# A change to a kernel

A Trainium2 kernel in Tile. Each change is traced through the code before it is run; then its result is given, and at the end why.

## The inputs

From the reference program:

~~~python
kernel_name = 'mk_cond_resid_d1_seqx_r2_324d77'
_drawn_inputs = setup_inputs
def setup_inputs(seed: int=0):
    np.random.seed(seed)
    _w = jnp.asarray
    def _rec_inputs():
        import jax
        import jax.numpy as jnp
        _rk = jax.random.key(seed)
        x = 7.22e-05 + 1 * jax.random.normal(jax.random.fold_in(_rk, 1), (16, 512, 1024), jnp.float32)
        _lenS = 512 - jax.random.randint(jax.random.fold_in(_rk, 7), (16,), 0, max(1, 512 // 4) + 1, jnp.int32)
        _lenS2 = 512 - jax.random.randint(jax.random.fold_in(_rk, 8), (16,), 0, max(1, 512 // 4) + 1, jnp.int32)
        cond_2048 = jax.random.bernoulli(jax.random.fold_in(_rk, 11), 0.5063, (16, 1024)).astype(jnp.float32)
        return (x, cond_2048)
    x, cond_2048 = _rec_inputs()
    def _L0_cond_setup():
        import jax, jax.numpy as jnp
        import numpy as np
        NH = 8
        NEG = -1e+30
        key = jax.random.key(seed)
        k1, k2, k3, k4 = jax.random.split(key, 4)
        B, D, T = (4, 512, 1024)
        x = jax.random.normal(k1, (B, D, T), dtype=jnp.float32)
        mask = jax.random.randint(k2, (B, T), 0, 2).astype(jnp.float32)
        lim = float(np.sqrt(6.0 / (D + D)))
        Wq = jax.random.uniform(k3, (D, D), dtype=jnp.float32, minval=-lim, maxval=lim)
        Wo = jax.random.uniform(k4, (D, D), dtype=jnp.float32, minval=-lim, maxval=lim)
        return {'x': x, 'mask': mask, 'Wq': Wq, 'Wo': Wo}
    _L0_cond_all = _L0_cond_setup()
    _L0_cond_in = {k: v for k, v in _L0_cond_all.items() if k in ('Wq', 'Wo')}
    del _L0_cond_all
    return {'x': x, 'cond_2048': cond_2048, 'L0_cond_Wq': _L0_cond_in['Wq'], 'L0_cond_Wo': _L0_cond_in['Wo']}
def setup_inputs(seed=0):
    import zlib
    import numpy as np
    out = dict(_drawn_inputs(seed))
    spreads = {}
    factors = {}
    for name, (base, spread) in spreads.items():
        noise = np.random.default_rng([zlib.crc32(name.encode()), seed]).standard_normal(out[name].shape)
        drawn = base * np.exp(spread * noise) if base else spread * noise
        out[name] = jnp.asarray(drawn.astype(out[name].dtype))
    for name, factor in factors.items():
        out[name] = (out[name] * factor).astype(out[name].dtype)
    return out
~~~

## The kernel

This version passes the check below. Parts that the changes do not touch are left out, as marked.

~~~python
from contextlib import ExitStack, contextmanager
import numpy as np
import concourse.bacc as bacc
import concourse.bass as bass
import concourse.tile as tile
from concourse import mybir
from concourse.bass_utils import run_bass_kernel_spmd
from concourse.masks import make_identity
F32 = mybir.dt.float32
F32R = mybir.dt.float32r
F16 = mybir.dt.float16
I32 = mybir.dt.int32
AF = mybir.ActivationFunctionType
ALU = mybir.AluOpType
AX = mybir.AxisListType
PS = bass.MemoryType.PSUM
P = 128
D = 512
T = 1024
H = 8
DK = 64
NP = H // 2
DC = D // P
TB = T // P
SCALE = 0.125
NEG = -1.0e30
C = 544
CT = C - 512
CH = C // 2
CQ = C + 2
CM = C
HG = H // 2
CI = T - 512 - 3 * P - CT
NB = TB + 1
NMIN = 384
MMAX = 60.0
MMIN = 2.0 ** -13
SX = 256.0
SW = 4096.0
XMAX = 32768.0
WMAX = 16384.0
HPO = 300
class Fast:
    def __init__(self, ctx, tc, x, x_nat, mask_t, wq_t, wo_t, out):
# ... lines 45 to 47 left out
        pool = lambda name, bufs, **k: ctx.enter_context(tc.tile_pool(name=name, bufs=bufs, **k))
# ... lines 49 to 54 left out
        self.st = {}
# ... lines 56 to 60 left out
    def sb(self, shape, dt, tag, bufs=1):
        return self.one.tile(shape, dt, tag=tag, bufs=bufs, name=tag)
    def pm(self, shape):
        return self.ps_m.tile(shape, F32, tag="m", name="pm")
    def setup(self, mask_t):
        nc, const = self.nc, self.const
        B = self.B
        fixed = self.fixed = lambda name, shape, dt=F32: const.tile(shape, dt, name=name)
# ... lines 69 to 71 left out
        nc.vector.memset(self.tri, 1.0)
        nc.gpsimd.affine_select(out=self.tri, in_=self.tri, pattern=[[1, P]], compare_op=ALU.is_gt, fill=0.0,
                                base=0, channel_multiplier=-1)
        self.on16 = fixed("on16", [P, P], F16)
        nc.vector.memset(self.on16, 1.0)
        def iota(name, shape, pattern, base=0, mult=0, dt=F32):
            t = fixed(name, shape, dt)
            nc.gpsimd.iota(t, pattern=pattern, base=base, channel_multiplier=mult,
                           allow_small_or_imprecise_dtypes=True)
            return t
        self.tok = iota("tok", [P, TB], [[P, TB]], 0, 1)
# ... lines 83 to 96 left out
    def setup2(self):
# ... lines 98 to 106 left out
        for t in self.rcol + self.smcol:
            nc.gpsimd.memset(t, 0.0)
        self.big = fixed("big", [P, self.B + 2])
        self.par = fixed("par", [P, 2])
        nc.vector.tensor_tensor(self.par, self.quad[:, 0:2], self.quad[:, 2:4], ALU.add)
# ... lines 112 to 116 left out
    def load(self, name, c, half=None, after=None):
        if name not in self.w:
            self.w[name] = tuple(self.fixed("w" + name + k, [P, DC, D], F16) for k in "hl")
        cols = slice(0, D) if half is None else slice(half * D // 2, (half + 1) * D // 2)
        raw = self.sb([P, D], F32, "xa", 13)[:, cols]
        self.once(self.nc.sync.dma_start(out=raw, in_=self.src[name][c * P:(c + 1) * P, cols]), after)
        self.raw[name, c, half] = raw, cols
    def split(self, name, c, half=None):
        nc = self.nc
        raw, cols = self.raw[name, c, half]
        hi, lo = (w[:, c, cols] for w in self.w[name])
        nc.scalar.activation(hi, raw, AF.Copy, scale=SW)
        nc.vector.scalar_tensor_tensor(lo, raw, SW, hi, ALU.mult, ALU.subtract)
    def slots(self, b0, b1):
        nc = self.nc
        B = b1 - b0
        NC = B * TB
# ... lines 134 to 139 left out
        pr = self.pm([P, B, TB])
        nc.tensor.matmul(pr, lhsT=self.tri, rhs=mh, start=True, stop=False)
        for s in range(1, TB):
            nc.tensor.matmul(pr[:, :, s:], lhsT=self.on16, rhs=mh[:, :, :TB - s], start=False, stop=(s == TB - 1))
# ... lines 144 to 170 left out
    def facts(self, b0, b1):
        nc = self.nc
        B = b1 - b0
# ... lines 174 to 190 left out
        pe = self.pm([P, B])
        nc.tensor.matmul(pe, lhsT=self.on16, rhs=eh, start=True, stop=True)
        nc.vector.tensor_scalar(t, pe, float(T), None, ALU.is_equal)
        nc.vector.tensor_tensor(ok, ok, t, ALU.mult)
# ... lines 195 to 217 left out
    def behind(self, *ins):
        with ExitStack() as st:
            for i in ins:
                st.enter_context(self.tc.issue_after(i))
            yield
    def once(self, dma, after):
        if after is not None:
            self.tc.add_manual_dep(dma.ins, after.name,
                                   mybir.DependencyInfo(mybir.DependencyClass.Sync, mybir.DependencyReason.DATA),
                                   reason="other transfers come first")
    def warm(self, n):
        t = self.ps_av.tile([P, P], F32, tag="av", name="warm")
        with self.behind(self.pe):
            for _ in range(n):
                self.nc.tensor.matmul(t, lhsT=self.on16, rhs=self.on16, start=True, stop=True)
    def rows(self, idx, tile):
        n = idx.shape[0]
        with self.behind(*self.pool):
            self.pool = [self.nc.gpsimd.indirect_dma_start(out=tile[:n], out_offset=None, in_=self.x,
                                                           in_offset=bass.IndirectOffsetOnAxis(ap=idx, axis=0)).ins]
        return tile
    def gather(self, b, j):
        s = self.st[b]
        if j < 4:
            s["xa"].append(self.rows(s["idx"][:, j:j + 1], self.sb([P, D], F32, "xa", 13)))
        else:
            s["xt"] = self.rows(s["idx"][:CT, 4:5], self.sb([P, D], F32, "xt"))
    def start(self, b):
        s = self.st[b] = {"xa": [], "xx": [], "v": [], "c": [], "nm": [], "corr": [], "rd": [], "xm": []}
        s["ms2"] = self.sb([P, 2 * DC], F32, "ms2", 2)
    def load_half(self, b, k, after=None):
        c, h = k // 2, k % 2
        t = self.sb([P, T // 2], F32, *((("xm", 2), ("ub", 3), ("xi", 4), ("xi", 4))[k // 2 if b < 2 else 0]))
        self.once(self.nc.sync.dma_start(out=t, in_=self.x_nat[b, c * P:(c + 1) * P, h * T // 2:(h + 1) * T // 2]), after)
        self.st[b]["xm"].append(t)
    def sum_half(self, b, k):
        s = self.st[b]
        with self.behind(*self.exp):
            self.nc.scalar.activation(s["xm"][k], s["xm"][k], AF.Copy, accum_out=s["ms2"][:, k:k + 1])
    def xsplit(self, dst, src, scaled=False):
        nc = self.nc
        with self.tc.high_priority(offset=HPO):
            if scaled:
                nc.vector.tensor_copy(self.xh[dst], src)
                self.xs = nc.vector.tensor_tensor(self.xl[dst], src, self.xh[dst], ALU.subtract).ins
            else:
                nc.scalar.activation(self.xh[dst], src, AF.Copy, scale=SX)
                self.xs = nc.vector.scalar_tensor_tensor(self.xl[dst], src, SX, self.xh[dst], ALU.mult, ALU.subtract).ins
    def range_x(self, b, c):
        nc, s = self.nc, self.st[b]
        if c == 0:
            s["top4"] = self.sb([P, DC], F32, "top4", 2)
        nc.vector.tensor_reduce(s["top4"][:, c:c + 1], self.xh[:, c, :CM + 1], AX.X, ALU.max, apply_absolute_value=True)
        if c == DC - 1:
            nc.vector.tensor_reduce(self.big[:, b:b + 1], s["top4"], AX.X, ALU.max)
    def range_w(self, name):
        wh = self.w[name][0]
        k = self.B + "qo".index(name)
        self.nc.vector.tensor_reduce(self.big[:, k:k + 1], wh, AX.XY, ALU.max, apply_absolute_value=True)
    def ranges(self):
        nc, B = self.nc, self.B
        ok = self.sb([P, B + 2], F16, "okr")
        nc.vector.tensor_scalar(ok[:, :B], self.big[:, :B], XMAX, None, ALU.is_le)
        nc.vector.tensor_scalar(ok[:, B:], self.big[:, B:], WMAX, None, ALU.is_le)
        pe = self.pm([P, B + 2])
        nc.tensor.matmul(pe, lhsT=self.on16, rhs=ok, start=True, stop=True)
        least = self.sb([P, 1], F32, "okl")
        nc.vector.tensor_reduce(least, pe, AX.X, ALU.min)
        nc.vector.tensor_scalar(least, least, float(P), None, ALU.is_equal)
        nc.vector.tensor_scalar(self.ok, self.ok, least, None, ALU.mult)
    def xt(self, b, k):
        nc, s = self.nc, self.st[b]
        n = P if k < 4 else CT
        x = s["xa"][k] if k < 4 else s["xt"]
        if b == 0:
            pt = self.ps_s.tile([P, 2, D], F32, tag="s", name="pss")[:, 0, :DC * n].rearrange("p (c n) -> p c n", c=DC)
        else:
            pt = self.pm([P, DC, n])
        for c in range(DC):
            self.pe = nc.tensor.transpose(pt[:, c, :], x[:n, c * P:(c + 1) * P], self.ident[:n, :n]).ins
        self.last_xt = self.pe
        self.xsplit((slice(None), slice(None), slice(k * P, k * P + n)), pt)
        self.last_xs = self.xs
        if k == 4:
            ms = self.sb([P, DC], F32, "ms", 2)
            m = s["ms2"].rearrange("p (c h) -> p c h", h=2)
            with self.behind(s["at"]):
                nc.vector.tensor_tensor(ms, m[:, :, 0], m[:, :, 1], ALU.add)
            nc.vector.tensor_scalar(ms, ms, SX / T, None, ALU.mult)
            self.xsplit((slice(None), slice(None), CM), ms, True)
    def query(self, b, e, g):
        nc, s = self.nc, self.st[b]
        if e == 0 and g == 0:
            s["q"] = self.sb([P, DC, CQ], F32, "q")
        cols = slice(0, CH) if g == 0 else slice(CH, CQ)
        pq = self.pm([P, CQ - CH])[:, :cols.stop - cols.start]
        wh, wl = self.w["q"]
        k = 0
        for c in range(DC):
            for w, xx in ((wh, self.xh), (wh, self.xl), (wl, self.xh)):
                nc.tensor.matmul(pq, lhsT=w[:, c, e * P:(e + 1) * P], rhs=xx[:, c, cols],
                                 start=(k == 0), stop=(k == 3 * DC - 1))
                k += 1
        nc.scalar.activation(s["q"][:, e, cols], pq, AF.Copy, scale=1.0 / (SX * SW))
        if g:
            q = s["q"][:, e, NMIN:C]
            nc.vector.tensor_tensor(q, q, s["hr"], ALU.mult)
    def qsplit(self, b, e):
# ... lines 326 to 337 left out
        nc.sync.dma_start(out=xx[up, 3, :], in_=hl[up, 0, :])
        s["xx"].append(xx)
    def squares(self, v, dst, act=False, first=False):
        nc = self.nc
        sq = self.sb([P, H, DK], F32, "tmp", 2)[:, :v.shape[1]]
        if act:
            i = nc.scalar.activation(sq, v, AF.Square).ins
            if first:
                self.exp = [i]
        else:
            nc.vector.tensor_tensor(sq, v, v, ALU.mult)
        nc.vector.tensor_reduce(dst, sq, AX.X, ALU.add)
    def value(self, b, e):
        nc, s = self.nc, self.st[b]
        if e == 0:
            s["sd"] = self.sb([P, DC, H], F32, "sd")
        pv = self.pm([P, 4, P])
        for k in range(4):
            nc.tensor.transpose(pv[:, k, :], s["q"][:, e, k * P:(k + 1) * P], self.ident)
        v = self.sb([P, 4, P], F32, "v", 6)
        nc.scalar.copy(v, pv)
        s["v"].append(v)
        self.squares(v.rearrange("p k (h d) -> p (k h) d", h=2), s["sd"][:, e, :], e < 2 if b == 0 else e == 0, b == 0)
    def value_tail(self, b, g):
        nc, s = self.nc, self.st[b]
        if g == 0:
            s["vt"] = []
            s["sdt"] = self.sb([P, H], F32, "sdt")
        q = self.sb([P, 2, HG, CT], F32, "qt")
        nc.scalar.copy(q, s["q"][:, 2 * g:2 * g + 2, 512:C].unsqueeze(2).broadcast_to([P, 2, HG, CT]))
        pv = self.pm([P, 2, P])
        for k in range(2):
            nc.tensor.transpose(pv[:, k, :], q[:, k].rearrange("p r t -> p (r t)"), self.ident)
        v = self.sb([P, HG, DK], F32, "tmp", 2)
        split = lambda t: t.rearrange("p (k h) d -> p k h d", h=2)
        nc.vector.tensor_tensor(split(v), pv.rearrange("p k (h d) -> p k h d", h=2),
                                self.par.unsqueeze(1).unsqueeze(3).broadcast_to([P, 2, 2, DK]), ALU.mult)
        self.squares(v, s["sdt"][:, HG * g:HG * g + HG], g == (b > 0), b == 0)
        t = self.sb([P, 2, HG, DK], F32R, "vt", 3)
        nc.scalar.copy(t[:, 0], v)
        nc.vector.tensor_tensor(t[:, 1], v, t[:, 0].bitcast(F32), ALU.subtract)
        s["vt"].append(t)
    def shift(self, b, g):
        self.top(b, g)
        self.bottom(b, g)
    def top(self, b, g):
        nc, s = self.nc, self.st[b]
        hs = slice(HG * g, HG * g + HG)
        wide = self.smcol[g]
        sm = wide[:, :HG]
        nc.vector.tensor_reduce(sm.rearrange("p (e h) -> p e h", h=2),
                                s["sd"][:, 2 * g:2 * g + 2, :].rearrange("p e (k h) -> p e h k", h=2), AX.X, ALU.max)
        nc.vector.tensor_tensor(sm, sm, s["sdt"][:, hs], ALU.max)
        pt = self.pm([P, P])
        nc.tensor.transpose(pt, wide, self.ident)
        m = s["m"] = self.sb([P, 1], F32, "m", 2)
        nc.vector.tensor_reduce(m, pt, AX.X, ALU.max)
    def bottom(self, b, g):
        nc, s = self.nc, self.st[b]
        m = s["m"]
        pb = self.pm([P, HG])
        s["at"] = nc.tensor.matmul(pb, lhsT=m.broadcast_to([P, P]), rhs=self.ident[:, :HG], start=True, stop=True).ins
        nm = self.sb([P, HG + 1], F32, "nm", 4)
        nc.vector.tensor_scalar(nm[:, :HG], pb, -SCALE, None, ALU.mult)
        t = self.sb([P, HG], F32, "nq", 2)
        nc.vector.tensor_tensor(t, nm[:, :HG], self.quad, ALU.mult)
        s["top"] = nc.vector.tensor_reduce(nm[:, HG:], t, AX.X, ALU.add).ins
        okm = self.sb([P, HG], F32, "okm")
        nc.vector.tensor_scalar(okm, nm[:, :HG], -MMAX, None, ALU.is_ge)
        nc.vector.scalar_tensor_tensor(okm, nm[:, :HG], -MMIN, okm, ALU.is_le, ALU.mult)
        ok1 = self.sb([P, 1], F32, "ok1")
        nc.vector.tensor_reduce(ok1, okm, AX.X, ALU.min)
        nc.vector.tensor_tensor(self.ok[:, b:b + 1], self.ok[:, b:b + 1], ok1, ALU.mult)
        corr = self.sb([P, HG + 1], F32, "corr", 6)
        nc.scalar.activation(corr, nm, AF.Exp)
        nc.vector.tensor_scalar(corr, corr, self.npad[:, b:b + 1], None, ALU.mult)
        s["nm"].append(nm)
        s["corr"].append(corr)
    def means(self, b):
        nc, s = self.nc, self.st[b]
        s["mq"] = self.sb([P, DC], F32, "mq", 3)
        nc.vector.tensor_scalar(s["mq"], s["q"][:, :, CM], SX, None, ALU.mult)
    def scores(self, b, p, i):
        nc, s = self.nc, self.st[b]
        if "z" not in s:
            s["z"] = self.sb([P, H, 4], F32, "z", 2)
            s["zt"] = self.sb([P, 2], F32, "zt", 2)
        if i is None:
            pt = self.ps_s.tile([P, 2, 512], F32, tag="s", name="pss")
            for a in range(2):
                for g in range(2):
                    for r in range(HG):
                        xx, k = s["xx"][2 * p + r // 2], r % 2
                        nc.tensor.matmul(pt[r * CT:(r + 1) * CT, g, :CH], lhsT=xx[:, 2 * k, 512:C],
                                         rhs=xx[:, 2 * k + a, g * CH:(g + 1) * CH], start=(a == 0), stop=(a == 1))
            t = self.sb([P, C], F32, "p", 9)
            nc.scalar.activation(t.rearrange("p (g c) -> p g c", g=2), pt[:, :, :CH], AF.Exp,
                                 bias=s["nm"][p][:, HG:], scale=SCALE, accum_out=s["zt"][:, p:p + 1])
            hi = self.sb([P, C], F32R, "c", 3)
            lo = t.bitcast(F32R)
            nc.vector.tensor_copy(hi, t)
            nc.vector.tensor_tensor(lo, t, hi.bitcast(F32), ALU.subtract)
            s["pt"] = self.sb([P, 2, C], F32R, "pt")
            half = slice(0, DK), slice(DK, P)
            for k in range(2):
                nc.sync.dma_start(out=s["pt"][half[k], k, :].bitcast(F32), in_=hi[half[k]].bitcast(F32))
                nc.sync.dma_start(out=s["pt"][half[1 - k], k, :].bitcast(F32), in_=lo[half[k]].bitcast(F32))
            return None
        xx, k = s["xx"][p // 2], p % 2
        pt = self.ps_s.tile([P, 2, 512], F32, tag="s", name="pss")
        for a in range(2):
            for g in range(2):
                nc.tensor.matmul(pt[:, g, :CH], lhsT=xx[:, 2 * k, i * P:(i + 1) * P],
                                 rhs=xx[:, 2 * k + a, g * CH:(g + 1) * CH], start=(a == 0), stop=(a == 1))
        t = self.sb([P, C], F32, "p", 9)
        self.exp = [nc.scalar.activation(t.rearrange("p (g c) -> p g c", g=2), pt[:, :, :CH], AF.Exp,
                                         bias=s["nm"][p // HG][:, p % HG:p % HG + 1], scale=SCALE,
                                         accum_out=s["z"][:, p, i:i + 1]).ins]
        return t
    def attend(self, b, p, i, ps):
        nc, s = self.nc, self.st[b]
        if i == 0:
            s["pav"] = self.ps_av.tile([P, 2, 512], F32, tag="av", name="pav")
        for g in range(2):
            for k in range(2):
                cols = slice(g * CH, (g + 1) * CH)
                if i < 4:
                    nc.tensor.matmul(s["pav"][k * DK:(k + 1) * DK, g, :CH], lhsT=s["v"][p][:, i, k * DK:(k + 1) * DK],
                                     rhs=ps[k][:, cols], start=(i == 0), stop=False)
                else:
                    nc.tensor.matmul(s["pav"][:, g, :CH], lhsT=s["vt"][p // 2][:, k, p % 2 * 2:p % 2 * 2 + 2, :],
                                     rhs=s["pt"][:, p % 2, cols], start=False, stop=(k == 1))
        if i == 4:
            c = self.sb([P, C], F32, "c", 3)
            nc.scalar.copy(c.rearrange("p (g c) -> p g c", g=2), s["pav"][:, :, :CH])
            s["c"].append(c)
    def recip(self, b, p):
        self.recip_sums(b, p)
        self.recip_rows(b, p)
    def recip_sums(self, b, p):
        nc, s = self.nc, self.st[b]
        hs, g = slice(2 * p, 2 * p + 2), p // 2
        corr = s["corr"][g]
        r = self.rcol[p % 2][:, :9]
        m = r[:, :8].rearrange("p (h k) -> p h k", k=4)
        k = 9 if p % 2 == 0 else 8
        nc.vector.tensor_tensor(m, s["z"][:, hs, :], corr[:, p % 2 * 2:p % 2 * 2 + 2].unsqueeze(2).broadcast_to([P, 2, 4]), ALU.subtract)
        if k == 9:
            nc.vector.tensor_tensor(r[:, 8:], s["zt"][:, g:g + 1], corr[:, HG:], ALU.subtract)
        nc.vector.tensor_scalar(r[:, :k], r[:, :k], 1e-35, 1.0 / SX, ALU.max, ALU.mult)
        nc.vector.reciprocal(r[:, :k], r[:, :k])
        nc.vector.tensor_tensor(m, m, self.hit[:, b, :].unsqueeze(1).broadcast_to([P, 2, 4]), ALU.mult)
        if k == 9:
            nc.vector.tensor_tensor(r[:, 8:], r[:, 8:], self.hit_t[:, b:b + 1], ALU.mult)
    def recip_rows(self, b, p):
        nc, s = self.nc, self.st[b]
        g, k = p // 2, 9 if p % 2 == 0 else 8
        pt = self.pm([P, P])
        nc.tensor.transpose(pt, self.rcol[p % 2], self.ident)
        rr = self.sb([9, P], F32, "rr", 2)
        with self.tc.high_priority(offset=HPO):
            nc.vector.tensor_copy(rr[:k], pt[:k])
        rd = self.dram.tile([9, P], F32, tag="rd", name="rd")
        s["rd"].append(rd)
        nc.sync.dma_start(out=rd[:k], in_=rr[:k])
        rb = self.sb([P, C], F32, "rb", 2)
        for k in range(2):
            half = slice(k * DK, (k + 1) * DK)
            nc.sync.dma_start(out=rb[half, :512],
                              in_=rd[4 * k:4 * k + 4, :].rearrange("k t -> (k t)").unsqueeze(0).broadcast_to([DK, 512]))
            t = (2 * p + k) % HG * CT
            nc.sync.dma_start(out=rb[half, 512:], in_=s["rd"][2 * g][8:9, t:t + CT].broadcast_to([DK, CT]))
        s.setdefault("rb", {})[p] = rb
    def norm(self, b, p):
        nc, s = self.nc, self.st[b]
        group = self.group[b]
        k = b - group[0]
        o = k * CT
        if p == 0:
            s["ch"] = self.sb([P, NP, 512], F16, "ch") if b < self.B - 1 else self.xh[:, :, :512]
            s["cl"] = self.sb([P, NP, 512], F16, "cl") if b < self.B - 1 else self.xl[:, :, :512]
            if k == 0:
                s["ct"] = self.sb([P, NP, P], F16, "cth"), self.sb([P, NP, P], F16, "ctl")
            else:
                s["ct"] = self.st[b - 1]["ct"]
            th, tl = s["ct"]
# ... lines 524 to 535 left out
    def product(self, ch, cl, cols, po=None, es=range(DC)):
        nc = self.nc
        if po is None:
            po = self.pm([P, D])
        wh, wl = self.w["o"]
        for e in es:
            for k, (a, w) in enumerate(((ch, wh), (ch, wl), (cl, wh))):
                nc.tensor.matmul(po[:cols.stop - cols.start], lhsT=a[:, e, cols], rhs=w[:, e, :],
                                 start=(e == 0 and k == 0), stop=(e == DC - 1 and k == 2))
        return po
    def plus(self, x, po):
        self.nc.vector.scalar_tensor_tensor(x, po, 1.0 / (SX * SW), x, ALU.mult, ALU.add)
    def project(self, b, i, *part):
        s = self.st[b]
        po = self.product(s["ch"], s["cl"], slice(i * P, (i + 1) * P), *part)
        x = s["xa"][i]
        with self.tc.high_priority(offset=HPO):
            self.plus(x, po)
        self.scatter(s["idx"][:, i:i + 1], x)
    def late(self, b, j, tag="xi", bufs=4):
        s = self.st[b]
        idx = s["tails"][:len(self.group[b]) * CT] if j == 4 else s["idx"][:P if j < 8 else CI, j:j + 1]
        s.setdefault("xi", {})[j] = self.rows(idx, self.sb([P, D], F32, tag, bufs)), idx
    def project_tail(self, b, *part):
        nc, s = self.nc, self.st[b]
        group = self.group[b]
        n = len(group) * CT
        m = n if "ub" in s else n + len(group)
        po = self.product(*s["ct"], slice(0, m), *part)
        if m > n:
            us = self.sb([P, D], F32, "tmp", 2)
            nc.scalar.activation(us[n:m], po[n:m], AF.Copy, scale=1.0 / (SX * SW))
            self.spread(group, [us[k:k + 1, :] for k in range(n, m)])
        x, idx = s["xi"][4]
        self.plus(x[:n], po[:n])
        self.scatter(idx, x[:n])
    def project_means(self, b):
        nc = self.nc
        group = self.group[b]
        n = len(group)
        m = self.sb([P, 2, NP, n], F16, "um")
        for k, o in enumerate(group):
            mq = self.st[o]["mq"]
            nc.vector.tensor_copy(m[:, 0, :, k], mq)
            nc.vector.tensor_tensor(m[:, 1, :, k], mq, m[:, 0, :, k], ALU.subtract)
        po = self.product(m[:, 0], m[:, 1], slice(0, n))
        us = self.sb([P, D], F32, "tmp", 2)
        nc.scalar.activation(us[:n], po[:n], AF.Copy, scale=1.0 / (SX * SW))
        self.spread(group, [us[k:k + 1, :] for k in range(n)])
    def spread(self, group, rows):
        nc = self.nc
        ud = self.dram.tile([len(group), D], F32, tag="ud", name="ud")
        for k, row in enumerate(rows):
            nc.sync.dma_start(out=ud[k:k + 1, :], in_=row)
        for k, o in enumerate(group):
            ub = self.st[o]["ub"] = self.sb([P, D], F32, "ub", 3)
            nc.sync.dma_start(out=ub, in_=ud[k:k + 1, :].broadcast_to([P, D]))
    def rest(self, b, j):
        x, idx = self.st[b]["xi"][j]
        n = idx.shape[0]
        self.nc.vector.tensor_tensor(x[:n], x[:n], self.st[b]["ub"][:n], ALU.add)
        self.scatter(idx, x[:n])
    def scatter(self, idx, x):
        i = self.nc.gpsimd.indirect_dma_start(out=self.out, out_offset=bass.IndirectOffsetOnAxis(ap=idx, axis=0),
                                              in_=x, in_offset=None).ins
        self.tc.declare_no_dep(i, group="scatter", reason="the slots of all batches are different rows")
        self.tc.add_to_no_dep_group("scatter", i)
        self.scatters.append(i)
        self.pool = [i]
    def last(self, b, todo):
        for f in todo:
            f()
        s = self.st[b]
        self.recip(b, 3)
        pos = []
        for i in range(2):
            t = self.ps_s.tile([P, 2, D], F32, tag="s", name="pss")
            pos += [t[:, k, :] for k in range(2)]
        pos.append(self.pm([P, D]))
        for i in range(4):
            self.product(s["ch"], s["cl"], slice(i * P, (i + 1) * P), pos[i], range(3))
        self.norm(b, 3)
        tails = slice(0, len(self.group[b]) * CT)
        self.product(*s["ct"], tails, pos[4], range(1))
        for i in range(4):
            if i == 2:
                self.product(*s["ct"], tails, pos[4], range(1, 3))
            self.project(b, i, pos[i], range(3, DC))
        self.project_tail(b, pos[4], range(3, DC))
    def run(self, flag):
        B = self.B
        L = lambda f, *a: lambda: f(*a)
        S = [(p, i) for p in range(NP) for i in range(4)]
        S.insert(2, (0, None))
        S.insert(13, (1, None))
        N = len(S)
        def xt(n):
            return [(0.45, L(self.xt, n, c)) for c in range(4)] + [(0.25, L(self.xt, n, 4))]
        def query(n, e, g):
            u = [(1.37, L(self.query, n, e, g))]
            return u + [(0, L(self.qsplit, n, e))] if g else u
        def value(n, e):
            return [(0.45, L(self.value, n, e))]
        def project(o, *i):
            return [(2.6, L(self.project, o, k)) for k in i]
        self.group = {}
        ends = list(range(B - 3, -1, -3))[::-1] + [B - 1]
        tails, rests = {}, {}
        for i, e in enumerate(ends):
            g = list(range(ends[i - 1] + 1 if i else 0, e + 1))
            for k, b in enumerate(g):
                self.group[b] = g
                rests.setdefault(min(e + 1 + k, B - 1), []).append(b)
            tails[e + 1] = e
        for b in range(2):
            self.start(b)
        for c in range(DC):
            self.load("q", c, 0)
        self.slots(0, 2)
        self.warm(36)
        self.index(0)
        for j in range(5):
            self.gather(0, j)
        for k in range(2 * DC):
            self.load_half(0, k)
        for k in range(2 * DC):
            self.sum_half(0, k)
        with self.behind(self.st[0]["at"]):
            for c in range(DC):
                self.split("q", c, 0)
            self.setup2()
        self.warm(60)
        for k in range(3):
            self.xt(0, k)
            self.warm(8)
        for c in range(DC):
            self.load("q", c, 1, self.pe)
        def index1():
            with self.behind(self.last_xs):
                self.index(1)
            for j in range(5):
                self.gather(1, j)
        def shift0():
            with self.tc.high_priority(offset=HPO):
                self.shift(0, 0)
        first = query(0, 0, 0) + xt(0)[3:] + [(0, L(self.facts, 0, 2))] + query(0, 1, 0) + query(0, 0, 1)
        first += [(0, index1)] + value(0, 0) + query(0, 1, 1)[:1]
        first += [(0, L(self.split, "q", c, 1)) for c in range(DC)]
        first += [(0, lambda k=k: self.load_half(1, k, self.last_xt)) for k in range(2 * DC)]
        first += value(0, 1) + [(0, L(self.value_tail, 0, 0))] + query(0, 2, 0) + query(0, 2, 1)[:1]
        first += [(0, L(self.sum_half, 1, k)) for k in range(3)] + [(0, shift0)]
        for _, f in first:
            f()
        with self.behind(self.st[0]["top"]):
            for _, f in query(0, 1, 1)[1:] + query(0, 2, 1)[1:]:
                f()
        begin = [(1.5, lambda: None)] + query(0, 3, 0) + value(0, 2) + query(0, 3, 1) + value(0, 3)
        begin += [(0.3, L(self.value_tail, 0, 1)), (0, L(self.means, 0))]
        begin += [(0, L(self.load, "o", c)) for c in range(DC)]
        begin += [(0, L(self.range_x, 0, c)) for c in range(DC)] + [(0, L(self.range_w, "q"))]
        groups = [(g, min(h, B)) for g, h in ((2, 4), (4, 8), (8, 12), (12, 16)) if g < B]
        todo, ready, whole = [], [], []
        for b in range(B + 1):
            o, n = b - 1, b + 1
            if b == B:
                self.last(o, todo)
                break
            free, early, late = {}, ([], []), []
            if b >= 1:
                early = [(0, L(self.recip_sums, o, 3))], [(0.1, L(self.recip_rows, o, 3))]
                late = [(0, L(self.norm, o, 3))]
            if n < B:
                ahead = 4
                if b in tails:
                    free[0] = [L(self.late, o, 4)]
                    late += [(2.6, L(self.project_tail, o))]
                    ahead = 3
                for x in rests.get(b, []):
                    for j in range(5, 9):
                        if j < 5 + ahead:
                            free.setdefault(0, []).append(L(self.late, x, j))
                        else:
                            late.append((0, L(self.late, x, j)))
                        late.append((0, L(self.rest, x, j)))
            P_ = (lambda *i: project(o, *i)) if b else (lambda *i: [])
            tp, bt = [(0.1, L(self.top, b, 1))], [(0.1, L(self.bottom, b, 1))]
            if n < B:
                m = xt(n)[:1] + early[0] + xt(n)[1:3] + early[1] + xt(n)[3:] + tp + query(n, 0, 0) + query(n, 0, 1) + bt + value(n, 0)
                m += query(n, 1, 0) + late + P_(0) + query(n, 1, 1) + P_(1)
                m += [(0, L(self.range_x, n, c)) for c in range(DC)]
                r = P_(2) + value(n, 1) + [(0.25, L(self.value_tail, n, 0))] + query(n, 2, 0) + query(n, 2, 1)
                r += query(n, 3, 0) + [(0.1, L(self.top, n, 0))] + value(n, 2) + query(n, 3, 1)
                r += [(0.1, L(self.bottom, n, 0))] + P_(3) + value(n, 3)
                r += [(0.25, L(self.value_tail, n, 1)), (0, L(self.means, n))]
                if b + 2 < B:
                    m += [(0.5, L(self.index, b + 2))]
                    for j in range(5):
                        r.insert(2 * j + 1, (0, L(self.gather, b + 2, j)))
                if b == 0:
                    for c in range(DC):
                        r.insert(1 + 3 * c, (0, L(self.split, "o", c)))
                m += r
            else:
                places = [("xi", 4), ("xa", 13)]
                come = [[(0, L(self.late, x, j, *places[k % 2])) for j in range(5, 9)] for k, x in enumerate(rests[b])]
                leave = [[(0, L(self.rest, x, j)) for j in range(5, 9)] for x in rests[b]]
                free[0] = [f for _, f in come[0]]
                free[3] = [L(self.late, b, 4, "xa", 13)] + [f for _, f in come[1]]
                m = early[0] + early[1] + tp + bt + [(2.6, L(self.project_means, b))] + late + leave[0] + P_(0, 1)
                for c, l in zip(come[2:] + [[]], leave[1:]):
                    m += c + l
                m += P_(2, 3)
            for g in groups:
                if b == g[0] - 1:
                    m.insert(7, (0.1, L(self.facts, *g)))
                if b == g[0] - 2:
                    m.insert(7 if b == 0 else 0, (0.1, L(self.slots, *g)))
            if b == 1:
                m.append((0, L(self.range_w, "o")))
            if b == B - 1:
                m.append((0.1, self.ranges))
            if b == 0:
                m = begin + m
            if b + 2 < B:
                self.start(b + 2)
                for k in range(2 * DC):
                    at = 3 * k // 2 + (0 if b else 4)
                    free.setdefault(at, []).append(L(self.load_half, b + 2, k))
                    free.setdefault(at + 3, []).append(L(self.sum_half, b + 2, k))
            if b == 0:
                for k in range(3, 2 * DC):
                    free.setdefault(k // 2, []).append(L(self.sum_half, 1, k))
            total = sum(c for c, _ in m)
            done, pos = 0.0, 0
            for st, (p, i) in enumerate(S):
                for f in free.get(st, []):
                    f()
                if i is None:
                    self.scores(b, p, None)
                else:
                    ps = [self.scores(b, 2 * p, i)]
                    if i == 2 and whole:
                        whole.pop()()
                    ps.append(self.scores(b, 2 * p + 1, i))
                goal = total * (st + 1) / N
                fill = []
                while pos < len(m) and (done + m[pos][0] / 2 <= goal or st == N - 1):
                    fill.append(m[pos])
                    done += m[pos][0]
                    pos += 1
                big = st >= 4 and [c >= 1 for c, _ in fill if c > 0.1][:1] == [True]
                fill = [f for _, f in fill]
                now = []
                if i in (0, 2):
                    ready, todo = todo, []
                elif i in (1, 3):
                    now, ready = ready, []
                for f in fill + now if big else now + fill:
                    f()
                if i is not None:
                    todo.append(L(self.attend, b, p, i, ps))
                if i == 3:
                    (whole if p < 3 else todo).append(L(self.attend, b, p, 4, None))
                    if p < 3:
                        free.setdefault(st + 2, []).append(L(self.recip_sums, b, p))
                        free.setdefault(st + 3, []).append(L(self.recip_rows, b, p))
                        free.setdefault(st + 5, []).append(L(self.norm, b, p))
            self.st.pop(b - 4, None)
        bad = self.const.tile([1, 1], F32, name="bad")
        self.nc.vector.tensor_reduce(bad, self.ok[0:1, :], AX.X, ALU.add)
        self.nc.vector.tensor_scalar(flag, bad, -1.0, float(B), ALU.mult, ALU.add)
def general_batch(tc, pools, consts, b, x, mask, out):
    nc = tc.nc
    big, wrk, small, ps_s, ps_t, ps_o = pools
    ident, wq, wo = consts
    bs = bass.ds(b, 1)
    xt = big.tile([P, TB, D], F32, name="g_xt")
    nc.sync.dma_start(out=xt, in_=x[bs].rearrange("o (j p) d -> p (o j) d", p=P))
    cm = big.tile([P, T], F32, name="g_cm")
    nc.scalar.dma_start(out=cm, in_=mask[bs].broadcast_to([P, T]))
    rm = small.tile([P, TB], F32, name="g_rm")
    with nc.allow_non_contiguous_dma(reason="mask by token"):
        nc.scalar.dma_start(out=rm, in_=mask[bs].rearrange("o (j p) -> p (o j)", p=P))
    neg = big.tile([P, T], F32, name="g_neg")
    nc.vector.tensor_scalar(neg, cm, -1.0, -NEG, ALU.add, ALU.mult)
    xT = big.tile([P, DC, T], F32, name="g_xT")
    for c in range(DC):
        for g in range(2):
            pt = ps_t.tile([P, 4, P], F32, name="g_pt")
            for k in range(4):
                nc.tensor.transpose(pt[:, k, :], xt[:, 4 * g + k, c * P:(c + 1) * P], ident)
            nc.vector.tensor_copy(xT[:, c, g * 512:(g + 1) * 512], pt.rearrange("p k t -> p (k t)"))
    qT = big.tile([P, DC, T], F32, name="g_qT")
    for e in range(DC):
        for g in range(2):
            pq = ps_o.tile([P, 512], F32, name="g_po")
            for c in range(DC):
                nc.tensor.matmul(pq, lhsT=wq[:, c, e * P:(e + 1) * P], rhs=xT[:, c, g * 512:(g + 1) * 512],
                                 start=(c == 0), stop=(c == DC - 1))
            nc.scalar.copy(qT[:, e, g * 512:(g + 1) * 512], pq)
    v = big.tile([P, TB, D], F32, name="g_v")
    for j in range(TB):
        pt = ps_t.tile([P, 4, P], F32, name="g_pt")
        for e in range(DC):
            nc.tensor.transpose(pt[:, e, :], qT[:, e, j * P:(j + 1) * P], ident)
        nc.vector.tensor_copy(v[:, j, :], pt.rearrange("p k t -> p (k t)"))
    for i in range(TB):
        ctx = wrk.tile([P, D], F32, name="g_ctx")
        for h in range(H):
            r0, e = (h % 2) * DK, h // 2
            ps = ps_s.tile([P, T], F32, name="g_ps")
            for g in range(2):
                nc.tensor.matmul(ps[:, g * 512:(g + 1) * 512], lhsT=qT[r0:r0 + DK, e, i * P:(i + 1) * P],
                                 rhs=qT[r0:r0 + DK, e, g * 512:(g + 1) * 512], start=True, stop=True)
            lg = wrk.tile([P, T], F32, name="g_lg")
            nc.vector.scalar_tensor_tensor(lg, ps, SCALE, cm, ALU.mult, ALU.mult)
            nc.vector.tensor_tensor(lg, lg, neg, ALU.add)
            nc.vector.tensor_scalar(lg, lg, rm[:, i:i + 1], None, ALU.mult)
            mx = small.tile([P, 1], F32, name="g_mx")
            nc.vector.tensor_reduce(mx, lg, AX.X, ALU.max)
            nmx = small.tile([P, 1], F32, name="g_nmx")
            nc.vector.tensor_scalar(nmx, mx, -1.0, None, ALU.mult)
            z = small.tile([P, 1], F32, name="g_z")
            p = wrk.tile([P, T], F32, name="g_p")
            nc.scalar.activation(p, lg, AF.Exp, bias=nmx, scale=1.0, accum_out=z)
            rz = small.tile([P, 1], F32, name="g_rz")
            nc.vector.reciprocal(rz, z)
            pT = wrk.tile([P, TB, P], F32, name="g_pT")
            for g in range(2):
                pt = ps_t.tile([P, 4, P], F32, name="g_pt")
                for k in range(4):
                    nc.tensor.transpose(pt[:, k, :], p[:, (4 * g + k) * P:(4 * g + k + 1) * P], ident)
                nc.scalar.copy(pT[:, 4 * g:4 * g + 4, :], pt)
            pc = ps_o.tile([P, DK], F32, name="g_pc")
# ... lines 870 to 873 left out
        cT = wrk.tile([P, 4, P], F32, name="g_cT")
        pt = ps_t.tile([P, 4, P], F32, name="g_pt")
# ... lines 876 to 878 left out
        po = ps_o.tile([P, 512], F32, name="g_po")
        for e in range(DC):
            nc.tensor.matmul(po, lhsT=cT[:, e, :], rhs=wo[:, e, :], start=(e == 0), stop=(e == DC - 1))
        ot = wrk.tile([P, D], F32, name="g_ot")
        nc.vector.tensor_tensor(ot, po, xt[:, i, :], ALU.add)
        nc.sync.dma_start(out=out[bs, i * P:(i + 1) * P, :].rearrange("o p d -> (o p) d"), in_=ot)
def general(tc, x, mask, wq_t, wo_t, out, B):
# ... lines 886 to 888 left out
    with ExitStack() as c:
        pool = lambda name, bufs, **k: c.enter_context(tc.tile_pool(name=name, bufs=bufs, **k))
# ... lines 891 to 893 left out
        ident = k.tile([P, P], F32, name="g_ident")
        make_identity(nc, ident)
        wq = k.tile([P, DC, D], F32, name="g_wq")
        nc.sync.dma_start(out=wq, in_=wq_t.rearrange("(c p) e -> p c e", p=P))
        wo = k.tile([P, DC, D], F32, name="g_wo")
# ... lines 899 to 901 left out
def attention_kernel(tc, x, x_nat, mask_t, mask, wq_t, wo_t, out):
    nc = tc.nc
    B = x.shape[0] // T
    with tc.tile_pool(name="flag", bufs=1) as fp:
        flag = fp.tile([1, 1], I32, name="flag")
# ... lines 907 to 910 left out
        with tc.If(bad > 0):
            first = nc.vector.memset(flag, 0)
            for i in fast.scatters:
                tc.add_manual_dep(first.ins, i.name, mybir.DependencyInfo(mybir.DependencyClass.Sync, mybir.DependencyReason.DATA),
                                  reason="the rows are written again")
            general(tc, x, mask, wq_t, wo_t, out, B)
def arrays_of(x, cond_2048, L0_cond_Wq, L0_cond_Wo):
    B = x.shape[0]
    return {
        "x_in": np.ascontiguousarray(np.transpose(x, (0, 2, 1))).reshape(B * T, D),
        "x_nat_in": np.ascontiguousarray(x),
        "mask_t_in": np.ascontiguousarray(np.transpose(cond_2048.reshape(B, TB, P), (2, 0, 1))),
        "mask_in": np.ascontiguousarray(cond_2048),
        "wq_in": np.ascontiguousarray(np.transpose(L0_cond_Wq)),
        "wo_in": np.ascontiguousarray(np.transpose(L0_cond_Wo)),
    }
def kernel(x, cond_2048, L0_cond_Wq, L0_cond_Wo):
    nc = bacc.Bacc("TRN2", target_bir_lowering=False, num_devices=1)
    arrays = arrays_of(x, cond_2048, L0_cond_Wq, L0_cond_Wo)
    aps = [nc.dram_tensor(n, a.shape, mybir.dt.from_np(a.dtype), kind="ExternalInput").ap() for n, a in arrays.items()]
    out = nc.dram_tensor("y_out", arrays["x_in"].shape, F32, kind="ExternalOutput").ap()
    with tile.TileContext(nc) as tc:
        attention_kernel(tc, *aps, out)
    r = run_bass_kernel_spmd(nc, [arrays], core_ids=[0])
    B, d, t = x.shape
    return np.ascontiguousarray(np.transpose(r.results[0]["y_out"].reshape(B, t, d), (0, 2, 1)))
~~~

## The check

Each version is built for the chip and then run in the instruction-level simulator with its race detector on. The run must end, and the outputs must be finite and agree with the reference within bounds. A version can fail by a data race, a semaphore race, a deadlock, NaN or inf, wrong values, a read of memory that it has not written, or a refusal by the build. The simulator fills memory that was never written with NaN and refuses most reads of bytes that still belong to an earlier tile. Tile gives a tile its slot at its first write; tiles of one tag take their slots in the order in which the code first writes them, while other ready work may be reordered; a deadlock over slots is found when the kernel is built.

## Change 1, to the kernel above

~~~diff
--- before.py
+++ after.py
@@ -430,7 +430,7 @@
                         xx, k = s["xx"][2 * p + r // 2], r % 2
                         nc.tensor.matmul(pt[r * CT:(r + 1) * CT, g, :CH], lhsT=xx[:, 2 * k, 512:C],
                                          rhs=xx[:, 2 * k + a, g * CH:(g + 1) * CH], start=(a == 0), stop=(a == 1))
-            t = self.sb([P, C], F32, "p", 9)
+            t = self.sb([P, C], F32, "p", 14)
             nc.scalar.activation(t.rearrange("p (g c) -> p g c", g=2), pt[:, :, :CH], AF.Exp,
                                  bias=s["nm"][p][:, HG:], scale=SCALE, accum_out=s["zt"][:, p:p + 1])
             hi = self.sb([P, C], F32R, "c", 3)
@@ -449,7 +449,7 @@
             for g in range(2):
                 nc.tensor.matmul(pt[:, g, :CH], lhsT=xx[:, 2 * k, i * P:(i + 1) * P],
                                  rhs=xx[:, 2 * k + a, g * CH:(g + 1) * CH], start=(a == 0), stop=(a == 1))
-        t = self.sb([P, C], F32, "p", 9)
+        t = self.sb([P, C], F32, "p", 14)
         self.exp = [nc.scalar.activation(t.rearrange("p (g c) -> p g c", g=2), pt[:, :, :CH], AF.Exp,
                                          bias=s["nm"][p // HG][:, p % HG:p % HG + 1], scale=SCALE,
                                          accum_out=s["z"][:, p, i:i + 1]).ins]
@@ -627,8 +627,9 @@
         L = lambda f, *a: lambda: f(*a)
         S = [(p, i) for p in range(NP) for i in range(4)]
         S.insert(2, (0, None))
-        S.insert(13, (1, None))
+        S.insert(12, (1, None))
         N = len(S)
+        share = [0.15 if i == 1 else 0.7 if i is None else 1.0 for _, i in S]
         def xt(n):
             return [(0.45, L(self.xt, n, c)) for c in range(4)] + [(0.25, L(self.xt, n, 4))]
         def query(n, e, g):
@@ -694,7 +695,7 @@
         begin += [(0, L(self.load, "o", c)) for c in range(DC)]
         begin += [(0, L(self.range_x, 0, c)) for c in range(DC)] + [(0, L(self.range_w, "q"))]
         groups = [(g, min(h, B)) for g, h in ((2, 4), (4, 8), (8, 12), (12, 16)) if g < B]
-        todo, ready, whole = [], [], []
+        todo, held = [], []
         for b in range(B + 1):
             o, n = b - 1, b + 1
             if b == B:
@@ -774,28 +775,23 @@
                     self.scores(b, p, None)
                 else:
                     ps = [self.scores(b, 2 * p, i)]
-                    if i == 2 and whole:
-                        whole.pop()()
                     ps.append(self.scores(b, 2 * p + 1, i))
-                goal = total * (st + 1) / N
+                goal = total * sum(share[:st + 1]) / sum(share)
                 fill = []
                 while pos < len(m) and (done + m[pos][0] / 2 <= goal or st == N - 1):
                     fill.append(m[pos])
                     done += m[pos][0]
                     pos += 1
-                big = st >= 4 and [c >= 1 for c, _ in fill if c > 0.1][:1] == [True]
-                fill = [f for _, f in fill]
-                now = []
-                if i in (0, 2):
-                    ready, todo = todo, []
-                elif i in (1, 3):
-                    now, ready = ready, []
-                for f in fill + now if big else now + fill:
+                for _, f in fill:
                     f()
+                if i == 1:
+                    for f in todo:
+                        f()
+                    todo = []
                 if i is not None:
-                    todo.append(L(self.attend, b, p, i, ps))
+                    held.append(L(self.attend, b, p, i, ps))
                 if i == 3:
-                    (whole if p < 3 else todo).append(L(self.attend, b, p, 4, None))
+                    todo, held = held + [L(self.attend, b, p, 4, None)], []
                     if p < 3:
                         free.setdefault(st + 2, []).append(L(self.recip_sums, b, p))
                         free.setdefault(st + 3, []).append(L(self.recip_rows, b, p))
~~~

### Trace

1. The diff, hunk by hunk.
- Tag "p" (F32 [P, 544], 2176 bytes) goes from 9 to 14 slots, in both branches of `scores`.
- `S.insert(13, (1, None))` becomes `S.insert(12, (1, None))`. `share` is added.
- `todo, ready, whole` becomes `todo, held`.
- In the station loop, `goal` follows `share`. `whole.pop()()`, `big`, `now` and `ready` go. Attends of a pair wait in `held`, move to `todo` at i == 3, and are issued at i == 1. The `free.setdefault(st + 2 / 3 / 5)` lines stay.
- Affected: order of writes to "p", "c", "pt", "av", "v", "vt" and the stations where `recip_sums`, `recip_rows` and `norm` run. No shape changes.

2. Space. Tag "p" grows by 5 × 2176 = 10880 bytes per partition. The "xx" tiles of `qsplit` and `__init__` are left out, so the total cannot be formed. This stays an open risk and no finding.

3. Slots of "p". Pair 0 writes 2 tiles at each of its four i, so 8 tiles are held at its end. Pair 1 writes 2 at i = 0 and 2 at i = 1 before `for f in todo: f()` issues the readers: 12 live. The None tile of a pair is read by `tensor_copy`, `tensor_tensor` and the `lo` transfers, all issued in the same call, so it frees without any held attend. Across a batch edge: 8 from pair 3, plus 4 at stations 0 and 1, again 12, and None comes at station 2. With 14 slots no write waits on a reader issued later. Closed by the count and by `if i == 1`.

4. The stations by hand. After `S.insert(2, ...)`: 0 (0,0), 1 (0,1), 2 None, 3 (0,2), 4 (0,3), 5 (1,0), 6 (1,1), 7 (1,2), 8 (1,3), 9 (2,0), 10 (2,1), 11 (2,2), 12 (2,3), 13 (3,0). The old insert at 13 left (2,3) at 12. The new insert at 12 puts None at 12 and pushes (2,3) to 13. Then 14 (3,0), 15 (3,1), 16 (3,2), 17 (3,3). N = 18, so `st` runs 0 to 17.

5. "pt" (one slot). None 0 writes at station 2; its readers `attend(b, 0, 4)` and `attend(b, 1, 4)` are issued at stations 6 and 10. None 1 writes at 12, after both. Its readers are `attend(b, 2, 4)` at 15 and `attend(b, 3, 4)` at station 1 of the next batch, before that batch's None at 2. `s["pt"]` is looked up when the attend is called, so each finds the right tile. Closed.

6. "v" (6) and "vt" (3). `value(n, 1)` takes the slot of v(b-1, 3), whose attends are issued at station 1 of b; `value(n, 2)` needs v(b, 0), read at station 6, and comes late in `m`. vt(n, 1) takes the slot of vt(b, 0), last read at station 10 by `attend(b, 1, 4)`, and `value_tail(n, 1)` is at the end of `m`. Closed.

7. Is `bottom(b, 1)` still issued before station 9, which reads `s["nm"][1]`? The shares through station 8 sum to 7.0 of 14.0. For b = 0 the costs before it are begin 5.44, slots 0.1, xt 2.05, top 0.1, query 2.74 = 10.43, of a total near 21.75. The goal at station 8 is 10.87 and 10.43 + 0.05 fits. For later b the prefix is about 5 of some 30. Closed narrowly.

8. Is `norm(o, 3)` issued after `s["c"]` gets its fourth entry? That entry comes at station 1. In the last batch `project_means` (2.6) stands ahead of `late`, and 0.3 + 1.3 exceeds the goals at stations 0 and 1 (about 1). In other batches some 7 units stand ahead and the goal at 1 is about 2. Closed.

9. Do the `free` entries still fall within the batch? They are registered at i == 3.
- p = 0, st 4: sums at 6, rows at 7, norm at 9. `c[0]` is made at 6.
- p = 1, st 8: 10, 11, 13. `c[1]` is made at 10.
- p = 2, st 13: 15, 16, 18.
Station 18 does not exist, since `enumerate(S)` ends at 17. The next batch begins with `free, early, late = {}, ([], []), []`, so the entry is dropped. Before the change (2,3) stood at 12 and norm at 17, the last station. `late` calls only `norm(o, 3)`, and `last` only `norm(b, 3)`. So `norm(b, 2)` is never called, in any batch.

10. What stays unwritten? `norm` makes `s["ch"]` and `s["cl"]` as [P, NP, 512] F16 at p == 0 and is called once per pair; its writing lines are left out. Its inputs by pair are `s["c"]` and `s["rb"][p]`, the latter set per pair by `recip_rows`. The calls for 0, 1 and 3 supply planes 0, 1 and 3; at `norm(b, 1)`, station 13, `c[2]` does not even exist. Plane 2 of "ch", "cl", "cth" and "ctl" has no printed writer left.

11. Who reads it? At b = 1, `project(0, 0)` calls `product` with `es=range(DC)`; its matmul takes `lhsT=a[:, e, cols]` with e = 2. "ch" and "cl" have one slot each under their own tags, so no earlier tile put data there. These are bytes that nothing wrote, filled with NaN; a NaN would then go through PSUM and `plus` into x and the output. Only the last batch reads finite stale data, since its `ch` is `self.xh[:, :, :512]`.

12. Remaining places. In the printed lines "c" (3 slots) goes hi0, c0, c1, hi1, c2, c3: at most c1 is still live when hi1 comes, and c2, now without a reader, holds nothing up. The rb tile of pair 2 is likewise released unread. "av" allocations stay in attend order. Semaphores are Tile's own. Each PSUM group still begins with `start=(i == 0)` at its first attend and keeps i order within `held`. Closed.

13. Weighing. The lost `norm(b, 2)` is certain on every schedule, as it is a matter of Python indices, and is first met in the projection of batch 0. A refusal for space is possible but cannot be shown. Slots and ordering otherwise hold. The forecast is a read of never-written `ch` plane 2, with NaN in the outputs as its consequence.

Verdict before the run: it reads memory that it has not written, or goes out of bounds (chance of passing: 3 in 100).

### Result

The version read memory that it had not written, or went out of bounds.

~~~text
RuntimeError: Attempt to read data for sbuf tensor ch_1127 (id: 186) accessed memory that's uninitialized
~~~

## Trying a fix

Steps 9 to 11 found it: tensor `ch_1127` is the "ch" tile that `norm` makes, read uninitialized because the entry for `norm(b, 2)` is filed under station 18 of 0 to 17. The repair must issue that call inside the batch, after `c[2]` and its `rb`.

~~~diff
--- before.py
+++ after.py
@@ -796,5 +796,5 @@
                         free.setdefault(st + 2, []).append(L(self.recip_sums, b, p))
                         free.setdefault(st + 3, []).append(L(self.recip_rows, b, p))
-                        free.setdefault(st + 5, []).append(L(self.norm, b, p))
+                        free.setdefault(min(st + 5, N - 1), []).append(L(self.norm, b, p))
             self.st.pop(b - 4, None)
         bad = self.const.tile([1, 1], F32, name="bad")
~~~

For p = 2 the entry moves to station 17, after `recip_rows` at 16 and `c[2]` at 15; pairs 0 and 1 stay at 9 and 13. The new plane is then issued before `project` and `last` read it. The call again holds a "c" slot and an "rb" slot. The left-out lines of `norm` remain the main risk; a pass is likely. Chance of passing: 85 in 100.

The patched version passed the check.

The run confirms that `norm(b, 2)` at station 17 lets the kernel pass; it was not run on a chip. The patch cures the fault and keeps `share`, `held`, the 14 "p" slots and the insert at 12. It gives up one station between `recip_rows(b, 2)` and its `norm`, now one apart instead of two. The `st + 2` and `st + 3` entries end at 16 and need no clamp. The try was too strict where it said that the call must be issued inside the batch: it may also come after the batch's stations, as `norm` for pair 3 does, so long as it is issued before the products that read plane 2.

## Why change 1 failed

The rule comes from the Python of `run`: an entry in `free` is called only if its key is a station of the same batch, since nothing drains `free` before the next batch replaces it. Before the change, (2,3) stood at station 12, so 12 + 5 met the last station exactly, with no margin.

A chip would be harmed too (not run): the matmul would multiply whatever bytes SBUF held, and pair 2's context would be missing from every batch.

The trace in hindsight. The forecast was right; the run stopped at the read itself, so the NaN in the outputs of step 13 was not seen. Step 9 decided it, and steps 10 and 11 carried it to the unwritten plane. Recounted and holding: the stations of step 4, the share sums 7.0 and 14.0 and the costs 10.43 and 21.75 of step 7, the 12 live "p" tiles of step 3, and the slots of step 6.

Steps 10 and 11 rested on the left-out writing lines of `norm`; the message names the tensor and no plane. What step 11 says of the last batch holds only for `ch` and `cl`: its `ct` tiles have tags of their own, and `last` multiplies their plane 2 too, in `range(1, 3)`, so by step 10 that batch would also read bytes that nothing wrote. Step 2 left space open; the failing version reached the simulator and the patched version keeps 14 "p" slots, so that doubt is settled. The patched version also keeps `share` and `held`, which supports the closures of steps 7 and 8. No second fault showed.

To carry over. When a schedule list is reordered and work is registered at a station plus an offset, compute the largest such sum and compare it with the last station, then look for a drain that would run leftover entries before the dictionary is replaced.
